# A change to a kernel

A Trainium2 kernel in raw Bass. Each change is traced through the code before it is run; then its result is given, and at the end why.

## The inputs

From the reference program:

~~~python
kernel_name = 'mk_prb_d1_jaxref_r4_01e920'
_drawn_inputs = setup_inputs
def setup_inputs(seed: int=0):
    np.random.seed(seed)
    _w = jnp.asarray
    def _L0_attn_setup():
        import jax, jax.numpy as jnp
        import numpy as np
        B, N, C = (2, 512, 256)
        H = 16
        D = C // H
        key = jax.random.key(seed)
        ks = jax.random.split(key, 5)
        s = 0.02
        return {'x': jax.random.normal(ks[0], (B, N, C), dtype=jnp.float32), 'qkv_w': jax.random.normal(ks[1], (C, 3 * C), dtype=jnp.float32) * s, 'qkv_b': jax.random.normal(ks[2], (3 * C,), dtype=jnp.float32) * s, 'proj_w': jax.random.normal(ks[3], (C, C), dtype=jnp.float32) * s, 'proj_b': jax.random.normal(ks[4], (C,), dtype=jnp.float32) * s}
    _L0_attn_in = _L0_attn_setup()
    def _L0_ffn_setup():
        import jax, jax.numpy as jnp
        import numpy as np
        DIM = 256
        HIDDEN = 768
        SCALE = 1.0 / 127.0
        def _dequant(w_int, dtype):
            return w_int.astype(dtype) * jnp.asarray(SCALE, dtype)
        key = jax.random.key(seed)
        k_x, k_g, k_u, k_d = jax.random.split(key, 4)
        x = jax.random.normal(k_x, (4, 512, DIM), dtype=jnp.float32)
        w_gate = jax.random.randint(k_g, (HIDDEN, DIM), -127, 128, dtype=jnp.int32)
        w_up = jax.random.randint(k_u, (HIDDEN, DIM), -127, 128, dtype=jnp.int32)
        w_down = jax.random.randint(k_d, (DIM, HIDDEN), -127, 128, dtype=jnp.int32)
        return {'x': x, 'w_gate': w_gate, 'w_up': w_up, 'w_down': w_down}
    _L0_ffn_in = _L0_ffn_setup()
    _d = {'L0_attn_x': _L0_attn_in['x'], 'L0_attn_qkv_w': _L0_attn_in['qkv_w'], 'L0_attn_qkv_b': _L0_attn_in['qkv_b'], 'L0_attn_proj_w': _L0_attn_in['proj_w'], 'L0_attn_proj_b': _L0_attn_in['proj_b'], 'L0_ffn_w_gate': _L0_ffn_in['w_gate'], 'L0_ffn_w_up': _L0_ffn_in['w_up'], 'L0_ffn_w_down': _L0_ffn_in['w_down']}
    _x0 = _d['L0_attn_x']
    _d['L0_attn_x'] = jax.random.normal(jax.random.fold_in(jax.random.key(seed), 1), (8, 512, 256), dtype=_x0.dtype)
    del _x0
    return _d
def setup_inputs(seed=0):
    import zlib
    import numpy as np
    out = dict(_drawn_inputs(seed))
    spreads = {}
    factors = {'L0_attn_qkv_w': 64.0,
     'L0_attn_qkv_b': 64.0,
     'L0_attn_proj_w': 64.0,
     'L0_attn_proj_b': 64.0}
    for name, (base, spread) in spreads.items():
        noise = np.random.default_rng([zlib.crc32(name.encode()), seed]).standard_normal(out[name].shape)
        drawn = base * np.exp(spread * noise) if base else spread * noise
        out[name] = jnp.asarray(drawn.astype(out[name].dtype))
    for name, factor in factors.items():
        out[name] = (out[name] * factor).astype(out[name].dtype)
    return out
~~~

## The kernel

This version passes the check below. Parts that the changes do not touch are left out, as marked.

~~~python
from contextlib import ExitStack
import concourse.bass as bass
from concourse import mybir
F32 = mybir.dt.float32
F32R = mybir.dt.float32r
I32 = mybir.dt.int32
ALU = mybir.AluOpType
ACT = mybir.ActivationFunctionType
AX_X = mybir.AxisListType.X
P = 128
ROWS = 8
TOK = 512
NT = TOK // P
C = 256
KC = C // P
HEADS = 16
HD = C // HEADS
HG = 4
NG = HEADS // HG
PAIRS = HEADS // 2
HID = 768
KH = HID // P
STEPS = NG * NT
# ... lines 24 to 27 left out
HALF = 64
STACK = 3 * HD
WITH_MAX = STACK + 2
CHUNK_BANKS = 3
WARM_UP = 8
SPREADS = 4
STACK_LOADS = 4
HIGH_AT = (0, 1)
HIGHS_IN_DRAM = (slice(0, 3, 2), slice(1, 3))
# ... lines 37 to 63 stand in the diff
    (2, 0, "wgate", 0, 1), (2, 0, "wgate", 1, 1), (2, 0, "wgate", 2, 1),
# ... lines 65 to 75 stand in the diff
    return True
def is_max(like, kind, i):
    return kind == "max"
# ... lines 79 to 102 stand in the diff
    def __init__(self, at, like):
        self.at, self.like = at, like
    def has(self, offset):
        return 0 <= self.like + offset < ROWS
def chunks_of(like):
# ... lines 108 to 118 left out
def count(row, which, chunk=None, kind=None, index=None):
    like = row.like
    mine = chunks_of(like)
    if chunk is None:
        (chunk,) = [c for c in mine if c[2:4] == (kind, index)]
    total = sum(which(r, *c[2:4]) for r in range(-1, like) for c in chunks_of(r))
    total += sum(which(like, *c[2:4]) for c in mine[:mine.index(chunk) + 1])
    return total + sum(which(0, *c[2:4]) for c in STEADY) * (row.at - like)
def chunk_named(like, kind, index):
    (chunk,) = [c for c in chunks_of(like) if c[2:4] == (kind, index)]
# ... lines 129 to 136 left out
    before = sum(len(halved_of(r)) for r in range(row.like)) + halved_of(row.like).index(chunk) + 1
# ... lines 138 to 140 left out
    for bank in chunk[5]:
        mine = chunks_of(row.like)
        for back in range(row.like + 2):
# ... lines 144 to 149 left out
def build(nc, x, qkv_w, qkv_b, proj_w, proj_b, w_gate, w_up, w_down, out):
# ... lines 151 to 156 left out
    with ExitStack() as ctx:
        def sb(name, shape, dt=F32):
            return ctx.enter_context(nc.sbuf_tensor(name, shape, dt))
        def ps(name, shape):
            return ctx.enter_context(nc.psum_tensor(name, shape, F32))
        def sem(name):
            return ctx.enter_context(nc.semaphore(name))
        w_qkv = [sb(f"w_qkv{i}", [P, KC, 3 * C], F32R) for i in "hl"]
        w_g = [sb(f"w_g{i}", [P, KC, HID], F32R) for i in "hl"]
        w_u = [sb(f"w_u{i}", [P, KC, HID], F32R) for i in "hl"]
        w_d = [sb(f"w_d{i}", [P, KH, C], F32R) for i in "hl"]
        w_p = [sb(f"w_p{i}", [P, KC, C], F32R) for i in "hl"]
# ... lines 169 to 173 left out
        xn = sb("xn", [P, NT, C])
# ... lines 175 to 181 left out
        xn_t = [sb(f"xn_t{i}", [P, KC, TOK], F32R) for i in "hl"]
        qk_parts = [sb(f"qk_parts{i}", [P, 2, 2, TOK], F32R) for i in range(KC)]
        ot_parts = sb("ot_parts", [P, KC, 2, TOK], F32R)
# ... lines 185 to 190 left out
        low_squares = sb("low_squares", [P, 3])
        all_exact = sb("all_exact", [1, 1], I32)
        o_blocks = sb("o_blocks", [P, TOK // 32, 2 * HD])
        inv_sum = sb("inv_sum", [P, TOK // 32])
# ... lines 195 to 200 stand in the diff
        resid = sb("resid", [P, NT, C])
        raw = probs[:, :, :, :].rearrange("p a h n -> p (a h n)")
        raw_qkv = raw[:, 0:KC * 3 * C].rearrange("p (k n) -> p k n", k=KC)
        raw_p = raw[:, KC * 3 * C:KC * 4 * C].rearrange("p (k n) -> p k n", k=KC)
# ... lines 205 to 212 left out
        dense = ps("dense", [P, CHUNK_BANKS, TOK])
# ... lines 214 to 233 left out
        w_low = sem("w_low")
        w_float = sem("w_float")
        squares_done = sem("squares_done")
# ... lines 237 to 248 left out
        ot_high = sem("ot_high")
        ot_low0 = sem("ot_low0")
        ot_low1 = sem("ot_low1")
# ... lines 252 to 258 left out
        dense_done = sem("dense_done")
        act_done = sem("act_done")
        act_free = sem("act_free")
        dve_free = sem("dve_free")
        split_high = sem("split_high")
        split_low = sem("split_low")
# ... lines 265 to 273 left out
        rstd_done = sem("rstd_done")
        xn_done = sem("xn_done")
        turn_done = sem("turn_done")
# ... lines 277 to 282 stand in the diff
                return None
            at = SLOTS * step + slot - delay
            for g in groups:
                for back in (0, 1):
# ... lines 287 to 290 left out
        def bank_of(chunk):
            banks = chunk[5]
# ... lines 293 to 295 left out
        def halves(x):
            return x.rearrange("p (h n) -> p h n", h=2)
        def wait_freed(engine, row, chunk, bank=None):
            if chunk[2] == "max":
                engine.wait_ge(max_low, count(row, is_max, chunk))
            elif freed_by_act(row.like, *chunk[2:4]) and (not in_parts(row.like, *chunk[2:4]) or bank == chunk[5][0]):
                engine.wait_ge(act_free, count(row, freed_by_act, chunk))
            else:
                engine.wait_ge(dve_free, count(row, freed_by_dve, chunk))
        def last_bank(t):
            return (dense[:, t, :] if t < CHUNK_BANKS else st_bank[:, 0, :])[:, 0:C]
        def chunks_at(row, step, slot):
            return [c for c in chunks_of(row.like) if c[:2] == (step, slot)]
        def splits_at(row, step, slot):
# ... lines 310 to 317 stand in the diff
                return [c for c in chunks_at(row, step, slot) if c[2] == "gate"]
            return [c for c in chunks_at(row, step, 0) if c[2] == "gate" and slot == 2]
        def ups_first(row, step, slot):
            ups = [c[3] for c in chunks_at(row, step, slot) if c[2] == "up"]
            return [c for c in chunks_of(row.like) if c[2] == "gate" and c[3] in ups]
        def hidden_at(row, step, slot):
            found = []
# ... lines 325 to 331 stand in the diff
            return count(row, lambda like, k, i: k == kind, kind=kind, index=index)
        def pair_ahead(row, step, half):
            s = step + LEAD
            if not 0 <= STEPS * row.like + s < STEPS * ROWS:
# ... lines 336 to 344 left out
        def of_row(row, offset):
            return Row(row.at + offset, row.like + offset)
# ... lines 347 to 370 left out
        def _(sp):
            def load_x(at):
                for q in range(NT):
                    sp.dma_start(xn[32 * q:32 * (q + 1), :, :], x_blocks[at, q]).then_inc(x_in, 16)
            def turn(at):
                sp.wait_ge(turn_done, KC * at)
                places = x_turned.rearrange("(b r) (q n) -> q r b n", r=32, q=NT)
                for q in range(NT):
                    sp.dma_start(places[q], xn[32 * q:32 * (q + 1), :, :].rearrange("p t c -> p (t c)").rearrange(
                        "p (b n) -> p b n", n=P)).then_inc(turned_out, 16)
                sp.wait_ge(turned_out, 16 * NT * at)
                sp.dma_start(xn_wide, x_turned.rearrange("(k p) n -> p k n", p=P)).then_inc(turned_in, 16)
            def raw_weight(n, dst, src):
                sp.dma_start(dst, src).then_inc(w_in[n], 16)
            def spread_heads(row, kind, i):
                to, which = (q_spread, 0) if kind == "q" else (k_spread, 1)
                mine = to[P * i:P * (i + 1)]
                if row.like == -1:
                    sp.wait_ge(act_done, count(row, first_on_act, kind=kind, index=i))
                else:
                    sp.wait_ge(split_high, len(SPLITS) * row.at + SPLITS.index((kind, i)) + 1)
                high = qk_parts[i][:, which, HIGH_AT[which], :].bitcast(F32)
                sp.dma_start(mine[:, HIGHS_IN_DRAM[which]],
                             high.unsqueeze(1).broadcast_to([P, 2, TOK])).then_inc(spread[i], 16)
                if row.like == -1:
                    sp.wait_ge(dve_free, count(row, freed_by_dve, kind=kind, index=i))
                else:
                    sp.wait_ge(split_low, len(SPLITS) * row.at + SPLITS.index((kind, i)) + 1)
                sp.dma_start(mine[:, LOW_IN_DRAM[which]],
                             qk_parts[i][:, which, 1 - HIGH_AT[which], :].bitcast(F32)).then_inc(spread[i], 16)
# ... lines 401 to 403 left out
            def load_stack(row, g):
# ... lines 405 to 408 left out
                for half in range(2):
                    for stack, parts in ((q_stack, q_spread), (k_stack, k_spread)):
                        both = parts[P * (g // 2):P * (g // 2 + 1)].rearrange("(p r e d) a n -> r e (d a) p n", p=2, r=2,
                                                                             e=2)[:, g % 2]
                        first = HALF * half
                        sp.dma_start(stack[first:first + STACK, 2 * g:2 * g + 2].bitcast(F32),
                                     both[half]).then_inc(stack_in[g], 16)
            def load_max(row, g):
                sp.wait_ge(bias_in, 16)
                sp.wait_ge(max_low, count(row, is_max, kind="max", index=g))
                for part in range(2):
                    at = STACK + part
                    sp.dma_start(q_stack[at:at + HALF + 1:HALF, 2 * g:2 * g + 2].bitcast(F32),
                                 max_t[part][:, :].bitcast(F32)).then_inc(max_in[g], 16)
# ... lines 423 to 429 stand in the diff
                if row.has(-1):
                    sp.wait_ge(bias_in, 16)
                    sp.wait_ge(out_done[half], 16 * row.at)
                sp.dma_start(resid[:, tiles, :], x_rows[row.at, :, tiles]).then_inc(resid_in[half], 16)
            def step(row):
                if row.like == -1:
                    for half in range(2):
                        tiles = slice(half * NT // 2, (half + 1) * NT // 2)
                        sp.dma_start(xn[:, tiles, :], x_rows[0, :, tiles]).then_inc(x0_in[half], 16)
# ... lines 439 to 450 left out
                    sp.dma_start(p_bias[:, :], proj_b.partition_broadcast(P)).then_inc(bias_in, 16)
                if row.like == 0:
                    sp.wait_ge(dense_done, count(Row(-1, -1), any_chunk, kind="wdown", index=2))
                    sp.dma_start(w_last, proj_w[P:2 * P]).then_inc(w_last_in, 16)
# ... lines 455 to 464 stand in the diff
                    store(row, 0)
                    store(row, 1)
                if row.has(1):
# ... lines 468 to 480 stand in the diff
                    load_stack(row, 1)
                elif row.has(1):
                    load_stack(row, 1)
                    spread_heads(row, "q", 1)
# ... lines 485 to 489 left out
                if row.like == -1:
                    load_stack(row, 2)
                    load_stack(row, 3)
# ... lines 493 to 498 stand in the diff
                    for tiles in (slice(0, 2), slice(2, 3), slice(3, 4)):
                        sp.wait_ge(last_added, tiles.stop)
                        sp.dma_start(out_rows[row.at - 1, :, tiles],
                                     resid[:, tiles, :]).then_inc(out_done[tiles.start // 2], 16)
                    sp.wait_ge(out_done[0], 16 * ROWS)
                    sp.wait_ge(out_done[1], 16 * (ROWS + 1))
            rows_of(sp, step)
        @block.gpsimd
        def _(pool):
# ... lines 508 to 540 left out
            def split_into_low(item, n):
                kind, i = item
                pool.wait_ge(split_high, n + 1)
                if kind == "xn":
                    both, high, low = xn_wide[:, i, :], xn_t[0][:, i, :], xn_t[1][:, i, :]
                else:
                    both = whole[:, WHOLE_AT[kind, i], :]
                    which = 0 if kind == "q" else 1
                    high, low = (qk_parts[i][:, which, at, :] for at in (HIGH_AT[which], 1 - HIGH_AT[which]))
                nc.gpsimd.tensor_tensor(low, both, high.bitcast(F32), ALU.subtract).then_inc(split_low, 1)
            def divide(row, g):
                pool.wait_ge(inv_done, NG * row.at + g + 1)
                if NG * row.like + g > 1:
                    pool.wait_ge(ot_done, 2 * row.at + g // 2)
# ... lines 555 to 560 stand in the diff
                nc.gpsimd.tensor_tensor(ot_parts[:, i, 1, :], ot[:, :], ot_parts[:, i, 0, :].bitcast(F32),
                                        ALU.subtract).then_inc((ot_low0, ot_low1)[i], 1)
            def step(row):
# ... lines 564 to 570 left out
                for s in range(STEPS):
                    for slot in range(SLOTS):
                        if row.has(0) and (s, slot) in RESID_AT:
# ... lines 574 to 576 left out
                            for t in range(2 * half, 2 * half + 2):
                                nc.gpsimd.tensor_tensor(resid[:, t, :], resid[:, t, :], p_bias[:, :],
                                                        ALU.add).then_inc(resid_ready, 1)
                        if left_at(row, s, slot, DIVIDE):
                            divide(*left_at(row, s, slot, DIVIDE))
                        if left_at(row, s, slot, LOW, (1, 3)):
# ... lines 583 to 588 stand in the diff
                            hidden_product(row, chunk)
                        averaged = averaged_at(row, s, slot)
# ... lines 591 to 595 left out
        def _(act):
# ... lines 597 to 608 left out
            def take(row, chunk):
                _, _, kind, i, offset, _ = chunk
                bank = halves(dense[:, chunk[5][0], :]) if in_parts(row.like, kind, i) else bank_of(chunk)
# ... lines 612 to 625 left out
                elif kind == "v":
                    if row.has(0):
                        if row.like > 0 or i == 0:
                            act.wait_ge(dve_free, count(Row(row.at - 1 + (i == 0), row.like - 1 + (i == 0)), freed_by_dve,
                                                        kind="v", index=1 - i))
                        nc.scalar.activation(halves(v_part[:, :]), bank, ACT.Copy).then_inc(act_free, 1)
                        return
                    act.wait_ge(v_ones_ready, 1)
# ... lines 634 to 639 stand in the diff
                        act.wait_ge(max_in[(i - 1) % NG], 32 * (row.at + (1 if i else 0) + offset))
                    nc.scalar.activation(max_t[0][:, :], places, ACT.Copy).then_inc(max_high, 1)
                elif kind == "gate":
                    if number(Row(row.like, row.like), kind, i) > 2:
# ... lines 644 to 646 left out
                elif kind == "up":
                    if number(Row(row.like, row.like), kind, i) > 2:
                        act.wait_ge(hid_product, number(row, kind, i) - 2)
                    nc.scalar.activation(halves(hid[:, i % 2, :]), bank, ACT.Copy,
                                         scale=0.5 * QUANT ** 3).then_inc(act_free, 1)
                else:
                    w, cols = weight_place(kind, i)
                    nc.scalar.activation(w[0][cols], bank, ACT.Copy).then_inc(act_done, 1)
            def split_into_high(row, item, n):
# ... lines 656 to 662 stand in the diff
                    both = whole[:, WHOLE_AT[kind, i], :]
                    which = 0 if kind == "q" else 1
# ... lines 665 to 679 stand in the diff
                if row.has(-1):
                    act.wait_ge(dense_done, count(row, any_chunk, kind="proj", index=1))
                nc.scalar.activation(ot_parts[:, i, 0, :], ot[:, :], ACT.Copy).then_inc(ot_high, 1)
            def hidden_high(row, chunk):
                m = chunk[3]
                act.wait_ge(hid_product, number(row, "up", m))
                nc.scalar.activation(hid_t[0][:, m, :], gated[:, m % 2, :], ACT.Copy).then_inc(hid_high, 1)
            def step(row):
                if row.like == -1:
                    split_high_of_weights(0, w_qkv[0][:, :, 0:C], raw_qkv[:, :, 0:C])
                for s in range(STEPS):
                    for slot in range(SLOTS):
                        if row.has(0) and slot in (0, 2):
                            exp(row, s, slot // 2)
                        for item, n in splits_at(row, s, slot):
# ... lines 695 to 702 stand in the diff
                            if row.like == -1 and chunk[2:4] == ("xn", 1):
# ... lines 704 to 711 stand in the diff
                        for r, chunk in hidden_at(row, s, slot):
                            hidden_high(r, chunk)
            rows_of(act, step)
        @block.vector
        def _(dve):
            def statistics(t):
                nc.vector.bn_stats(stats[:, t, :], xn[:, t, :]).then_inc(stats_done, 1)
# ... lines 719 to 739 left out
            def take(row, chunk):
                _, _, kind, i, offset, _ = chunk
                bank = bank_of(chunk)
                if first_on_act(row.like, kind, i):
                    dve.wait_ge(act_done, count(row, first_on_act, chunk))
                else:
                    dve.wait_ge(dense_done, count(row, any_chunk, chunk))
                if kind == "xn":
                    nc.vector.tensor_tensor(halves(xn_t[1][:, i, :]), bank, halves(xn_t[0][:, i, :].bitcast(F32)),
                                            ALU.subtract).then_inc(dve_free, 1)
                elif kind in ("q", "k"):
                    which = 0 if kind == "q" else 1
                    high = HIGH_AT[which]
                    nc.vector.scalar_tensor_tensor(halves(qk_parts[i][:, which, 1 - high, :]), bank,
                                                   qk_bias[:, KC * which + i:KC * which + i + 1],
                                                   halves(qk_parts[i][:, which, high, :].bitcast(F32)),
                                                   ALU.add, ALU.subtract).then_inc(dve_free, 1)
# ... lines 757 to 767 stand in the diff
                    w, cols = weight_place(kind, i)
                    nc.vector.tensor_tensor(w[1][cols], bank, w[0][cols].bitcast(F32),
                                            ALU.subtract).then_inc(dve_free, 1)
            def split_maxima(row, chunk):
                dve.wait_ge(max_high, count(row, is_max, chunk))
                nc.vector.tensor_tensor(max_t[1][:, :], dense[0:HG * NT, chunk[5][0], 0:P], max_t[0][:, :].bitcast(F32),
# ... lines 774 to 781 stand in the diff
                    nc.vector.tensor_tensor(v_ones[:, 2 * i:2 * i + 2, :, 0:HD], part.rearrange(apart, t=2, d=HD),
                                            v_part[:, :].rearrange(apart, t=2, d=HD), ALU.add).then_inc(dve_free, 1)
                else:
                    place = whole[:, WHOLE_AT[kind, i], :]
                    nc.vector.tensor_tensor(place, part, place, ALU.add).then_inc(dve_free, 1)
            def leave(row, g):
                dve.wait_ge(pv_done, STEPS * row.at + NT * (g + 1))
# ... lines 789 to 862 left out
            def step(row):
                if row.like == -1:
# ... lines 865 to 871 left out
                    split_low(1, w_qkv[1][:, :, 0:C], raw_qkv[:, :, 0:C], w_qkv[0][:, :, 0:C])
                for s in range(STEPS):
                    for slot in range(SLOTS):
                        measured = measured_at(row, s, slot)
# ... lines 876 to 889 stand in the diff
                                split_maxima(row, chunk)
                        if measured and measured[0] == 0:
                            dve.wait_ge(x_in, 16 * NT * measured[1])
                        if measured:
                            statistics(measured[0])
                        if averaged is not None:
# ... lines 896 to 909 left out
        def _(pe):
            SPLIT = ((0, 0), (1, 0), (0, 1))
# ... lines 912 to 947 left out
            def probs_v(row, s):
# ... lines 949 to 957 left out
                for j in range(HG):
                    done = nc.tensor.matmul(o_bank[32 * j:32 * (j + 1), :], v_ones[:, kt, 8 * (g // 2) + 2 * j + g % 2, :],
                                            probs[:, (s - 1) % 2, j, :], start=kt == 0, stop=kt == NT - 1,
                                            tile_position=(0, 32 * j))
                done.then_inc(pv_done, 1)
            def product(bank, stationary, moving, tiles, parts=SPLIT, moving_low=None):
                for n, (a, b) in enumerate(parts):
                    if b == 1 and moving_low is not None:
                        pe.wait_ge(dve_free, moving_low)
                    for k in range(tiles):
                        done = nc.tensor.matmul(bank, stationary(a, k), moving(b, k), start=n == 0 and k == 0,
# ... lines 969 to 972 left out
            def half_product(spec, swap, some=slice(None)):
                banks, stationary, moving, terms = spec
                for n, (a, b, k) in list(enumerate(terms))[some]:
                    for r in range(2):
                        h = (r + swap) % 2
                        rows = slice(HALF * r, HALF * (r + 1))
                        done = nc.tensor.matmul(banks[h], stationary(h, a, k)[rows], moving(h, b, k)[rows],
                                                start=swap == 0 and n == 0, stop=swap == 1 and n == len(terms) - 1,
                                                tile_position=(HALF * r, 0))
                return done
            def product_in_parts(row, chunk, last):
# ... lines 984 to 1010 stand in the diff
            def terms_of(parts, tiles):
                return [(a, b, k) for a, b in parts for k in range(tiles)]
            def wait_banks(row, chunks):
                for chunk in chunks:
                    for r, user, bank in users_before(row, chunk):
                        if user not in chunks or r.like != row.like:
                            wait_freed(pe, r, user, bank)
            def chunk_before(row, chunk, exact):
                _, _, kind, i, offset, _ = chunk
                bank = dense[:, chunk[5][0], :]
# ... lines 1021 to 1024 left out
                if kind in ("q", "k"):
# ... lines 1026 to 1030 left out
                    low = count(row, freed_by_dve, kind="xn", index=1) if kind == "q" and i == 0 else None
                    return product(bank, lambda a, k: w_qkv[a][:, k, base:base + P],
                                   lambda b, k: xn_t[b][:, k, :], KC, moving_low=low)
                if kind == "v":
                    for u in range(2):
                        done = product(bank[:, C * u:C * (u + 1)], lambda a, k: xn_t[a][:, k, tile(2 * i + u)],
# ... lines 1037 to 1057 left out
            def transposed_rows(bank, i):
                for t in range(NT):
                    done = nc.tensor.transpose(bank[:, tile(t)], xn[:, t, tile(i)], ident[:, :])
                return done
            def chunk_products(row, chunk, exact):
                _, _, kind, i, offset, _ = chunk
                wait_banks(row, [chunk])
                if kind == "max":
                    pe.wait_ge(max_done, 2 * NT * (NG * (row.at + offset) + i + 1))
                    done = nc.tensor.transpose(dense[0:HG * NT, chunk[5][0], 0:P],
                                               neg_max[:, i % 2, :, :].rearrange("p r n -> p (r n)"), ident[:, :])
                else:
                    done = chunk_before(row, chunk, exact)
# ... lines 1071 to 1073 left out
            def spec_of(row, chunk, exact):
                _, _, kind, i, offset, _ = chunk
                made = made_together(row, chunk)
                if len(made) == 2:
                    banks = [dense[:, c[5][0], :] for c in made]
                else:
                    banks = [dense[:, b, 0:TOK // 2] for b in chunk[5]]
                if kind == "up":
                    return (banks, lambda h, a, k: (w_u, w_g)[h][a][:, k, tile(i)], lambda h, b, k: xn_t[b][:, k, :],
                            terms_of(STATIONARY_EXACT if exact else SPLIT, KC))
# ... lines 1084 to 1091 stand in the diff
                    product_in_parts(row, chunk, 0)
                    return
# ... lines 1094 to 1102 stand in the diff
                    if part == 2:
                        product_in_parts(row, chunk, 1).then_inc(dense_done, 1)
                    return
                spec = spec_of(row, chunk, exact)
# ... lines 1107 to 1113 left out
                done = half_product(spec, 1, some)
# ... lines 1115 to 1139 left out
            def sum_squares():
                pe.wait_ge(p_bias_ready, 1)
                pe.wait_ge(squares_done, 3)
                for n in range(3):
                    done = nc.tensor.matmul(o_bank[0:1, 0:1], minus_half[:, 0:1], low_squares[:, n:n + 1],
# ... lines 1145 to 1149 left out
            def chunks(row, s, slot, exact):
                for chunk in chunks_at(row, s, slot):
                    if row.like == -1 or chunk[2] == "max":
                        chunk_products(row, chunk, exact)
                    if row.like == -1 and chunk[2:4] == ("xn", 1):
                        stay_busy(8)
                    if row.like == -1 and chunk[2:4] == ("wdown", 2):
                        project_v_bias()
                    if row.like == -1 and chunk[2:4] == DECISION_AFTER:
                        sum_squares()
            def long_product(chunk):
                return chunk[2] == "down"
            def product_at(row, s):
                found = [c for c in products_of(row.like) if c[0] == s]
# ... lines 1164 to 1170 stand in the diff
                    if here:
                        end_product(row, here, exact, 0)
                    if row.has(0):
                        scores_t(row, s, 0)
                    if here:
                        end_product(row, here, exact, 1)
                    if pair_ahead(row, s, 0):
# ... lines 1178 to 1183 stand in the diff
                        project_first_half()
                    if 0 < STEPS * row.like + s <= STEPS * ROWS:
                        probs_v(row, s)
# ... lines 1187 to 1233 left out
~~~

## The check

Each version is built for the chip and then run in the instruction-level simulator with its race detector on. The run must end, and the outputs must be finite and agree with the reference within bounds. A version can fail by a data race, a semaphore race, a deadlock, NaN or inf, wrong values, a read of memory that it has not written, or a refusal by the build. The simulator fills memory that was never written with NaN and refuses most reads of bytes that still belong to an earlier tile.

## Change 1, to the kernel above

~~~diff
--- before.py
+++ after.py
@@ -37,27 +37,27 @@
 LOW_IN_DRAM = (1, 0)
 BUSY_AFTER_LAST = 6
 STEADY = [
-    (0, 0, "up", 4, 0, (2,)), (0, 0, "gate", 4, 0, (0,)),
-    (1, 0, "v", 1, 0, (1, 2)),
-    (2, 0, "up", 5, 0, (1,)), (2, 0, "gate", 5, 0, (0,)), (2, 1, "max", 1, 0, (2,)),
-    (3, 0, "proj", 0, -1, (1, 2)),
-    (4, 0, "proj", 1, -1, (0, 1)),
-    (5, 0, "q", 0, 1, (2, 1)),
-    (6, 0, "k", 0, 1, (0, 2)), (6, 1, "max", 2, 0, (1,)),
-    (7, 0, "q", 1, 1, (1, 0)),
-    (8, 0, "k", 1, 1, (1, 2)),
-    (9, 0, "down", 0, 0, (0, 1)),
-    (10, 0, "down", 1, 0, (1, 2)), (10, 1, "max", 3, 0, (0,)),
-    (11, 0, "up", 0, 1, (1,)), (11, 0, "gate", 0, 1, (0,)),
-    (12, 0, "up", 1, 1, (2,)), (12, 0, "gate", 1, 1, (1,)),
-    (13, 0, "up", 2, 1, (0,)), (13, 0, "gate", 2, 1, (2,)),
-    (14, 0, "up", 3, 1, (1,)), (14, 0, "gate", 3, 1, (0,)), (14, 1, "max", 0, 1, (2,)),
-    (15, 0, "v", 0, 1, (2, 1)),
+    (0, 0, "up", 5, 0, (0,)), (0, 0, "gate", 5, 0, (1,)),
+    (1, 0, "v", 1, 0, (2, 0)),
+    (2, 0, "proj", 0, -1, (2, 1)), (2, 0, "max", 1, 0, (0,)),
+    (3, 0, "proj", 1, -1, (0, 2)),
+    (4, 0, "q", 0, 1, (1, 0)),
+    (5, 0, "k", 0, 1, (1, 2)),
+    (6, 0, "q", 1, 1, (1, 0)), (6, 0, "max", 2, 0, (2,)),
+    (7, 0, "k", 1, 1, (1, 2)),
+    (8, 0, "down", 0, 0, (0, 1)),
+    (9, 0, "down", 1, 0, (1, 2)),
+    (10, 0, "up", 0, 1, (1,)), (10, 0, "gate", 0, 1, (0,)), (10, 0, "max", 3, 0, (2,)),
+    (11, 0, "up", 1, 1, (2,)), (11, 0, "gate", 1, 1, (1,)),
+    (12, 0, "up", 2, 1, (0,)), (12, 0, "gate", 2, 1, (2,)),
+    (13, 0, "up", 3, 1, (1,)), (13, 0, "gate", 3, 1, (0,)),
+    (14, 0, "up", 4, 1, (2,)), (14, 0, "gate", 4, 1, (1,)), (14, 0, "max", 0, 1, (0,)),
+    (15, 0, "v", 0, 1, (0, 2)),
 ]
-ENDS = {"proj": (6, 0), "up": (0, 1)}
+ENDS = {"up": (0, 1)}
 PART_TERMS = 6
 TOGETHER = {("up", i): ("gate", i) for i in range(KH)}
-IN_PARTS = tuple((kind, i) for kind in "vqk" for i in range(2))
+IN_PARTS = tuple((kind, i) for kind in ("v", "q", "k", "proj") for i in range(2))
 WPREP = ("wgate", "wup", "wdown")
 FIRST_IN_ORDER = [
     (0, 0, "xn", 0, 1), (0, 0, "xn", 1, 1), (1, 0, "q", 0, 1), (1, 2, "k", 0, 1),
@@ -65,11 +65,12 @@
     (3, 0, "wup", 0, 1), (3, 0, "wup", 1, 1), (3, 0, "wup", 2, 1),
     (4, 0, "wdown", 0, 1), (4, 0, "wdown", 1, 1), (4, 0, "wdown", 2, 1),
     (5, 0, "q", 1, 1), (6, 0, "k", 1, 1),
-    (7, 0, "gate", 0, 1), (7, 2, "up", 0, 1),
-    (10, 2, "gate", 1, 1), (11, 2, "up", 1, 1),
-    (12, 2, "gate", 2, 1), (13, 2, "up", 2, 1), (13, 2, "max", 0, 1),
-    (14, 2, "gate", 3, 1),
-    (15, 0, "up", 3, 1), (15, 2, "v", 0, 1),
+    (7, 0, "gate", 0, 1),
+    (10, 1, "up", 0, 1), (10, 2, "gate", 1, 1),
+    (11, 1, "up", 1, 1), (11, 2, "gate", 2, 1),
+    (12, 1, "up", 2, 1), (12, 2, "gate", 3, 1),
+    (13, 1, "up", 3, 1), (13, 2, "gate", 4, 1),
+    (14, 1, "max", 0, 1), (14, 2, "up", 4, 1), (15, 1, "v", 0, 1),
 ]
 FIRST = [c + ((n % CHUNK_BANKS,),) for n, c in enumerate(FIRST_IN_ORDER)]
 def any_chunk(like, kind, i):
@@ -79,24 +80,25 @@
 def in_parts(like, kind, i):
     return like >= 0 and (kind, i) in IN_PARTS
 def freed_by_act(like, kind, i):
-    return kind in ("v", "up") or like >= 0 and kind in ("q", "k")
+    return kind in ("v", "up") or like >= 0 and kind in ("q", "k", "proj")
 def freed_by_dve(like, kind, i):
     return in_parts(like, kind, i) or kind != "max" and not freed_by_act(like, kind, i)
 def first_on_act(like, kind, i):
     return kind == "gate" or like == -1 and kind in ("xn", "q", "k") + WPREP
 SPLITS = (("xn", 0), ("xn", 1), ("q", 0), ("k", 0), ("q", 1), ("k", 1))
 WHOLE_AT = {item: n % 2 for n, item in enumerate(SPLITS)}
-SQUARES_AFTER = ("gate", 1)
-DECISION_AFTER = ("max", 0)
-STATS_AT = ((5, 1), (6, 1), (7, 1), (10, 1))
-AVERAGE_AT = (10, 2)
-RESID_AT = ((8, 0), (9, 2))
+SQUARES_AFTER = (("wdown", 2), ("k", 1), ("max", 0))
+DECISION_AFTER = ("v", 0)
+STATS_AT = ((4, 1), (5, 1), (6, 1), (7, 1))
+AVERAGE_AT = (7, 2)
+RESID_AT = ((7, 0), (7, 1))
 ROW1_STATS_AT = ((4, 2), (5, 1), (5, 2), (6, 1))
-ROW1_AVERAGE_AT = (7, 2)
-TURN_AT = ((14, 1), (15, 1))
+ROW1_AVERAGE_AT = (13, 2)
+TURN_AT = ((12, 1), (13, 1))
 ROW1_TURN_AT = ((0, 1), (0, 2))
-TOKENS_SPLIT_AT = ((3, 1), (3, 2))
+TOKENS_SPLIT_AT = ((2, 2), (3, 1))
 HIGH_DELAY = 5
+FIRST_HIGH_DELAY = 2
 SLOTS = 3
 LEAVE, INVERT, DIVIDE, RETURN, HIGH, LOW = 1, 2, 2, 4, 5, 5
 class Row:
@@ -195,6 +197,7 @@
         o_norm = sb("o_norm", [P, TOK // 32, 2, HD])
         ot = sb("ot", [P, TOK])
         v_part = sb("v_part", [P, TOK])
+        p_part = sb("p_part", [P, KC, TOK])
         gated = sb("gated", [P, 2, TOK])
         hid = sb("hid", [P, 2, TOK])
         hid_t = [sb(f"hid_t{i}", [P, KH, TOK], F32R) for i in "hl"]
@@ -277,6 +280,7 @@
         turned_out = sem("turned_out")
         turned_in = sem("turned_in")
         resid_ready = sem("resid_ready")
+        projected = sem("projected")
         block = ctx.enter_context(nc.Block())
         def left_at(row, step, slot, delay, groups=range(NG)):
             if row.like == ROWS:
@@ -310,8 +314,8 @@
             if row.like == -1:
                 return []
             items = [("xn", n) for n in range(KC) if (step, slot) == TOKENS_SPLIT_AT[n] and row.has(0) and row.has(1)]
-            if slot == 2:
-                items += [c[2:4] for c in chunks_at(row, step, 0) if c[2:4] in SPLITS]
+            if slot == 1:
+                items += [c[2:4] for c in chunks_at(row, step - 1, 0) if c[2:4] in SPLITS]
             return [(item, len(SPLITS) * row.at + SPLITS.index(item)) for item in items]
         def gates_at(row, step, slot):
             if row.like == -1:
@@ -325,7 +329,7 @@
             for back in (1, 0):
                 r = Row(row.at - back, row.like - back)
                 if -1 <= r.like <= ROWS:
-                    before = SLOTS * (STEPS * back + step) + slot - HIGH_DELAY
+                    before = SLOTS * (STEPS * back + step) + slot - (FIRST_HIGH_DELAY if r.like < 0 else HIGH_DELAY)
                     found += [(r, c) for c in chunks_of(r.like) if c[2] == "up" and SLOTS * c[0] + c[1] == before]
             return found
         def number(row, kind, index):
@@ -423,7 +427,7 @@
             def store(row, half):
                 tiles = slice(half * NT // 2, (half + 1) * NT // 2)
                 sp.wait_ge(bias_in, 16)
-                sp.wait_ge(dve_free, count(row, freed_by_dve, kind="proj", index=half))
+                sp.wait_ge(projected, KC * (row.at - 1) + half + 1)
                 sp.dma_start(out_rows[row.at - 1, :, tiles], resid[:, tiles, :]).then_inc(out_done[half], 16)
             def load_resid(row, half):
                 tiles = slice(half * NT // 2, (half + 1) * NT // 2)
@@ -455,10 +459,10 @@
                 if row.like == -1:
                     sp.wait_ge(dense_done, count(row, any_chunk, kind="xn", index=1))
                     load_x(1)
-                elif row.has(1):
-                    turn(row.at + 1)
-                    if row.has(2):
-                        load_x(row.at + 2)
+                elif row.has(2):
+                    if row.like == 0:
+                        turn(1)
+                    load_x(row.at + 2)
                 if row.has(0):
                     load_max(row, 1)
                 if row.has(0) and row.has(-1):
@@ -468,13 +472,14 @@
                     spread_heads(row, "q", 0)
                 if row.has(0):
                     load_resid(row, 0)
+                    load_resid(row, 1)
+                if row.has(1):
+                    spread_heads(row, "k", 0)
+                if row.has(0):
                     load_max(row, 2)
                 if row.has(1):
-                    spread_heads(row, "k", 0)
                     heads_spread(row, 0)
                     load_stack(row, 0)
-                if row.has(0):
-                    load_resid(row, 1)
                 if row.like == -1:
                     spread_heads(row, "q", 1)
                     spread_heads(row, "k", 1)
@@ -493,6 +498,8 @@
                     load_max(row, 0)
                 elif row.has(1):
                     load_stack(row, 2)
+                    if row.has(2):
+                        turn(row.at + 2)
                     load_max(row, 0)
                     load_stack(row, 3)
                 if row.like == ROWS:
@@ -555,6 +562,13 @@
                 nc.gpsimd.tensor_tensor(o_norm[:, :, g % 2, :], o_blocks[:, :, 0:HD],
                                         inv_sum[:, :].unsqueeze(2).broadcast_to([P, TOK // 32, HD]),
                                         ALU.mult).then_inc((even_divided, odd_divided)[g % 2], 1)
+            def add_projection(row, chunk):
+                i = chunk[3]
+                pool.wait_ge(act_free, count(row, freed_by_act, chunk))
+                pool.wait_ge(dve_free, count(row, freed_by_dve, chunk))
+                both = resid[:, 2 * i:2 * i + 2, :]
+                nc.gpsimd.tensor_tensor(both, p_part[:, i, :].rearrange("p (t c) -> p t c", t=2), both, ALU.add
+                                        ).then_inc(projected, 1)
             def attention_low(row, g):
                 i = g // 2
                 pool.wait_ge(ot_high, 2 * row.at + i + 1)
@@ -583,6 +597,9 @@
                             attention_low(*left_at(row, s, slot, LOW, (1, 3)))
                         for item, n in splits_at(row, s, slot):
                             split_into_low(item, n)
+                        for chunk in chunks_at(row, s, 0) if slot == 2 else ():
+                            if chunk[2] == "proj":
+                                add_projection(row, chunk)
                         for r, chunk in hidden_at(row, s, slot):
                             hidden_low(r, chunk)
                         for chunk in gates_at(row, s, slot) if row.has(0) else ups_first(row, s, slot):
@@ -634,6 +651,10 @@
                     nc.scalar.activation(v_ones[:, 2 * i:2 * i + 2, :, 0:HD],
                                          bank.rearrange("p t (h d) -> p t h d", d=HD),
                                          ACT.Copy).then_inc(act_free, 1)
+                elif kind == "proj":
+                    if row.like > 1:
+                        act.wait_ge(projected, KC * (row.at - 2) + i + 1)
+                    nc.scalar.activation(halves(p_part[:, i, :]), bank, ACT.Copy).then_inc(act_free, 1)
                 elif kind == "max":
                     places = dense[0:HG * NT, chunk[5][0], 0:P]
                     if count(Row(row.like, row.like), is_max, chunk) > 1:
@@ -656,7 +677,7 @@
                 kind, i = item
                 if kind == "xn":
                     act.wait_ge(turned_in, 16 * (row.at + 1))
-                    act.wait_ge(dense_done, count(row, any_chunk, kind="gate", index=KH - 1))
+                    act.wait_ge(dense_done, count(row, any_chunk, kind="v", index=1))
                     both, high = xn_wide[:, i, :], xn_t[0][:, i, :]
                 else:
                     wait_freed(act, row, chunk_named(row.like, kind, i))
@@ -665,15 +686,16 @@
                     high = qk_parts[i][:, which, HIGH_AT[which], :]
                     act.wait_ge(spread[i], 16 * SPREADS * (row.at + 1))
                 nc.scalar.activation(high, both, ACT.Copy).then_inc(split_high, 1)
-            def square_lows():
-                act.wait_ge(dve_free, count(Row(-1, -1), freed_by_dve, kind="wdown", index=2))
-                act.wait_ge(w_low, 3)
-                for n, w in enumerate((w_g, w_u, w_d)):
-                    if n:
-                        act.wait_ge(squares_done, n)
-                    low = w[1][:, :, :].rearrange("p k n -> p (k n)").bitcast(F32)
-                    nc.scalar.activation(raw[:, 0:KH * C], low, ACT.Square,
-                                         accum_out=low_squares[:, n:n + 1]).then_inc(squares_done, 1)
+            def square_lows(n):
+                kind, w = (("wgate", w_g), ("wup", w_u), ("wdown", w_d))[n]
+                act.wait_ge(dve_free, count(Row(-1, -1), freed_by_dve, kind=kind, index=2))
+                if n == 0:
+                    act.wait_ge(w_low, 2)
+                else:
+                    act.wait_ge(squares_done, n)
+                low = w[1][:, :, :].rearrange("p k n -> p (k n)").bitcast(F32)
+                nc.scalar.activation(raw[:, 0:KH * C], low, ACT.Square,
+                                     accum_out=low_squares[:, n:n + 1]).then_inc(squares_done, 1)
             def attention_high(row, g):
                 i = g // 2
                 act.wait_ge(ot_done, 2 * row.at + i + 1)
@@ -695,8 +717,8 @@
                             split_into_high(row, item, n)
                         if left_at(row, s, slot, HIGH, (1, 3)):
                             attention_high(*left_at(row, s, slot, HIGH, (1, 3)))
-                        for chunk in chunks_at(row, s, slot):
-                            if chunk[2] not in ("gate", "proj", "down"):
+                        for chunk in sorted(chunks_at(row, s, slot), key=lambda c: c[2] != "max"):
+                            if chunk[2] not in ("gate", "down"):
                                 take(row, chunk)
                             if row.like == -1 and chunk[2] == "gate":
                                 take(row, chunk)
@@ -704,8 +726,8 @@
                                 split_high_of_weights(0, w_qkv[0][:, :, C:3 * C], raw_qkv[:, :, C:3 * C])
                             if row.like == -1 and chunk[2:4] == ("wdown", 2):
                                 split_high_of_weights(1, w_p[0][:, :, :], raw_p)
-                            if row.like == -1 and chunk[2:4] == SQUARES_AFTER:
-                                square_lows()
+                            if row.like == -1 and chunk[2:4] in SQUARES_AFTER:
+                                square_lows(SQUARES_AFTER.index(chunk[2:4]))
                         if row.has(0):
                             for chunk in gates_at(row, s, slot):
                                 take(row, chunk)
@@ -757,11 +779,8 @@
                 elif kind == "gate":
                     part = halves(gated[:, i % 2, :])
                     nc.vector.scalar_tensor_tensor(part, part, 1.0, bank, ALU.add, ALU.mult).then_inc(dve_free, 1)
-                elif kind in ("down", "proj"):
-                    if kind == "down":
-                        dve.wait_ge(resid_ready, NT * row.at + 2 * i + 2)
-                    else:
-                        dve.wait_ge(dve_free, count(of_row(row, -1), freed_by_dve, kind="down", index=i))
+                elif kind == "down":
+                    dve.wait_ge(resid_ready, NT * row.at + 2 * i + 2)
                     both = resid[:, 2 * i:2 * i + 2, :]
                     nc.vector.tensor_tensor(both, bank, both, ALU.add).then_inc(dve_free, 1)
                 else:
@@ -774,8 +793,15 @@
                                         ALU.subtract).then_inc(max_low, 1)
             def add_part(row, chunk):
                 _, _, kind, i, _, _ = chunk
+                part = dense[:, chunk[5][1], :]
+                if kind == "proj":
+                    dve.wait_ge(dense_done, count(row, any_chunk, chunk))
+                    dve.wait_ge(dve_free, count(of_row(row, -1), freed_by_dve, kind="down", index=i))
+                    both = resid[:, 2 * i:2 * i + 2, :]
+                    nc.vector.tensor_tensor(both, part.rearrange("p (t c) -> p t c", t=2), both, ALU.add
+                                            ).then_inc(dve_free, 1)
+                    return
                 dve.wait_ge(act_free, count(row, freed_by_act, chunk))
-                part = dense[:, chunk[5][1], :]
                 if kind == "v":
                     dve.wait_ge(pv_done, STEPS * row.at + (STEPS - 2 if i == 0 else 0))
                     apart = "p (t h d) -> p t h d"
@@ -876,14 +902,12 @@
                         averaged = averaged_at(row, s, slot)
                         if averaged is not None:
                             statistics_done(averaged)
-                        for chunk in chunks_at(row, s, slot):
-                            if chunk[2] == "proj":
-                                take(row, chunk)
                         if slot in (0, 2) and pair_ahead(row, s, slot // 2):
                             maxima(row, s, slot // 2)
                         for chunk in chunks_at(row, s, slot):
                             if chunk[2] == "down":
                                 take(row, chunk)
+                        for chunk in chunks_at(row, s, 0) if slot == 2 else ():
                             if in_parts(row.like, *chunk[2:4]):
                                 add_part(row, chunk)
                             if chunk[2] == "max":
@@ -984,27 +1008,38 @@
                 _, _, kind, i, _, _ = chunk
                 if kind == "v":
                     terms = [(h, a, b, k) for h in range(2) for a, b in SPLIT for k in range(KC)]
+                elif kind == "proj":
+                    terms = [(h, a, b, k) for k in range(KC) for a, b in ((0, 0), (0, 1), (1, 0)) for h in range(2)]
                 else:
                     terms = [(0, a, b, k) for a, b in SPLIT for k in range(KC)]
                 base = (0 if kind == "q" else C) + P * i
-                n = len(SPLITS) * row.at + SPLITS.index(("xn", 1)) + 1
+                of_each = [[t for t in terms if t[0] == h] for h in range(2)]
+                n = len(SPLITS) * row.at + 1
                 cut = len(terms) - len(terms) // PART_TERMS
                 for at in range(cut, len(terms)) if last else range(cut):
                     h, a, b, k = terms[at]
-                    if (kind, i) == ("q", 0) and k == 0 and (a, b) == (0, 0):
-                        pe.wait_ge(split_high, n)
-                    if (kind, i) == ("q", 0) and k == 0 and (a, b) == (0, 1):
-                        pe.wait_ge(split_low, n)
+                    if (kind, i) == ("q", 0) and (a, b) == (0, 0):
+                        pe.wait_ge(split_high, n + k)
+                    if (kind, i) == ("q", 0) and (a, b) == (0, 1):
+                        pe.wait_ge(split_low, n + k)
+                    if (kind, i, h) == ("proj", 0, 0) and (a, b) == (0, 0):
+                        pe.wait_ge(ot_low0, row.at)
+                        pe.wait_ge(ot_high, 2 * row.at - 1 + k)
+                    if (kind, i, h) == ("proj", 0, 0) and (a, b, k) == (1, 0, 1):
+                        pe.wait_ge(ot_low1, row.at)
                     for r in range(2):
                         rows = slice(HALF * r, HALF * (r + 1))
-                        if kind == "v":
+                        if kind in ("v", "proj"):
                             bank = dense[:, chunk[5][r], C * h:C * (h + 1)]
-                            stationary, moving = xn_t[a][rows, k, tile(2 * i + h)], w_qkv[b][rows, k, 2 * C:3 * C]
+                            if kind == "v":
+                                stationary, moving = xn_t[a][rows, k, tile(2 * i + h)], w_qkv[b][rows, k, 2 * C:3 * C]
+                            else:
+                                stationary, moving = ot_parts[rows, k, a, tile(2 * i + h)], w_p[b][rows, k, :]
                         else:
                             bank = dense[:, chunk[5][r], :]
                             stationary, moving = w_qkv[a][rows, k, base:base + P], xn_t[b][rows, k, :]
-                        done = nc.tensor.matmul(bank, stationary, moving, start=(a, b, k) == (0, 0, 0),
-                                                stop=(a, b, k) == (*SPLIT[-1], KC - 1), tile_position=(HALF * r, 0))
+                        done = nc.tensor.matmul(bank, stationary, moving, start=terms[at] == of_each[h][0],
+                                                stop=terms[at] == of_each[h][-1], tile_position=(HALF * r, 0))
                 return done
             def tile(t):
                 return slice(P * t, P * (t + 1))
@@ -1084,8 +1119,6 @@
                 if kind == "down":
                     return (banks, lambda h, a, k: hid_t[a][:, k, tile(2 * i + h)], lambda h, b, k: w_d[b][:, k, :],
                             terms_of(MOVING_EXACT if exact else SPLIT, KH))
-                return (banks, lambda h, a, k: ot_parts[:, k, a, tile(2 * i + h)], lambda h, b, k: w_p[b][:, k, :],
-                        terms_of(SPLIT, KC))
             def begin_product(row, chunk, exact):
                 wait_banks(row, made_together(row, chunk))
                 if in_parts(row.like, *chunk[2:4]):
@@ -1094,9 +1127,6 @@
                 if chunk[2:4] == ("down", 0):
                     pe.wait_ge(hid_high, KH * (row.at + 1))
                     pe.wait_ge(hid_low, KH * (row.at + 1))
-                elif chunk[2:4] == ("proj", 0):
-                    pe.wait_ge(ot_low0, row.at)
-                    pe.wait_ge(ot_low1, row.at)
                 half_product(spec_of(row, chunk, exact), 0).then_inc(half_made, 1)
             def end_product(row, chunk, exact, part):
                 if in_parts(row.like, *chunk[2:4]):
@@ -1164,7 +1194,8 @@
                 return found[0] if found else None
             def step(row, exact):
                 for s in range(STEPS):
-                    chunks(row, s, 0, exact)
+                    if row.like == -1:
+                        chunks(row, s, 0, exact)
                     here = product_at(row, s)
                     if here and s == 0:
                         begin_product(row, here, exact)
@@ -1178,6 +1209,8 @@
                         scores(row, s, 0)
                     if here:
                         end_product(row, here, exact, 2)
+                    if row.has(0):
+                        chunks(row, s, 0, exact)
                     if after_scores(row, s):
                         scores_t(row, s, 1)
                     if row.like == ROWS and s == 0:
~~~

### Trace

1. Hunks in order.
- `STEADY` is rescheduled: every chunk gets a new step or new banks, and "proj" moves to (2,0) and (3,0). `ENDS` loses "proj"; `IN_PARTS` gains "proj".
- `FIRST_IN_ORDER` gets new slots, a new order and the entries ("gate", 4) and ("up", 4); the new order and entries change the banks `n % 3`.
- `freed_by_act` gains "proj" for `like >= 0`. `SQUARES_AFTER`, `DECISION_AFTER`, the `STATS`/`AVERAGE`/`RESID`/`TURN`/`TOKENS` places and `FIRST_HIGH_DELAY` change.
- New buffer `p_part` [P, 2, 512] fp32, 4 KiB a partition; new semaphore `projected`.
- `splits_at` moves to slot 1 of the next step; `hidden_at` uses the new delay.
- SP: `store` waits on `projected`; the order of `turn`, `load_x`, `load_resid`, `load_max` and `spread_heads` changes.
- Pool: `add_projection` writes `resid`.
- ACT: `take` copies "proj" to `p_part`; the "xn" split waits on "v" 1; `square_lows(n)` is split in three; maxima are taken first.
- DVE: "proj" moves from `take` to `add_part`.
- PE: `product_in_parts` makes "proj", with new `terms`, waits and start/stop; the old spec and its waits are removed; `chunks` moves to the end of the part-2 work.

2. `resid` ordering. For a row r ≥ 1, DVE waits `dense_done` of the chunk and `dve_free` of "down" of row r-1, then adds the second bank into `resid`. Pool then waits `act_free` and `dve_free` of the same chunk and adds `p_part`, incrementing `projected`. For r = 1, i = 0 the store waits for `KC * 0 + 0 + 1` = 1; i = 1 waits for 2; for r = 7, 13 and 14. Pool increments twice a row in that order. `load_resid` follows with `out_done[half] >= 16 * row.at`. The read-modify-write chain is ordered by these lines.

3. Is `p_part` overwritten early? ACT waits `projected >= KC * (row.at - 2) + i + 1` for `row.like > 1`. For r = 6, i = 0 this is 9, the first consumption by row 5. For r = 7, i = 1 it is 12, which is row 6's second. The first write at r = 1 precedes the first Pool read through `act_free`. Closed by this wait for rows 6 and 7; in the Fori rows `row.like` is 1 and it is not issued, so there the order comes from ACT's waits on later Pool increments such as `split_low`. The Pool operands are SBUF only, so the GpSimd ban on PSUM is kept.

4. Can "proj" read `ot_parts` before it is made? For r = 1, k = 0: `ot_low0 >= 1`, `ot_high >= 1`; k = 1: `ot_high >= 2`. The attention halves of row 0 raise `ot_high` to 1 and 2. The low part of k = 1 is read only by `(1, 0, 1)`, before which stands `ot_low1 >= 1`. For r = 7: 7, 13 and 14, then 7. `i = 1` follows on the same queue. With 12 terms, `cut` is 10, so that last wait falls in the last part, before index 10. The counts agree.

5. The token waits. `n = 6 * row.at + 1`; "q" 0 waits `split_high` for n + k, that is 1 and 2 in row 0, matching "xn" 0 and 1 as the first two of `SPLITS`. `split_low` likewise. A per-k wait suffices, since each term reads only its own k.

6. Start flags in `product_in_parts`. Question: with h in the innermost place, do two groups stay open in one bank? The bank is `dense[:, chunk[5][r], C * h:C * (h + 1)]`: for a given r, h = 0 takes columns 0 to 255 and h = 1 takes 256 to 511 of the same 2 KiB bank, on all 128 partitions. The terms are now `for k ... for a, b ... for h`, so the list starts:
   - at 0: (h 0, a 0, b 0, k 0), equal to `of_each[0][0]`: start true.
   - at 1: (h 1, 0, 0, 0), equal to `of_each[1][0]`: start true.
   - at 2: (h 0, 0, 1, 0): start false.
   - at 3: (h 1, 0, 1, 0): start false.
   
   The Trainium skill's PSUM page states that a first-matmul flag clears the written bits of the whole 2 KiB bank over the quadrants written, and that a matmul without it overwrites where the bit is clear.

   By hand for r = 1, chunk ("proj", 0), banks (2, 1). At 0, bank 2 columns 0:256 receive the k = 0 high-by-high product of rows 0 to 63, and the bits are set. At 1, columns 256:512 are started: bank 2's bits are all cleared, and those of 256:512 are set. At 2, columns 0:256 find clear bits: the high-by-low product replaces the high-by-high product. Later terms add. Bank 1, for r = 1 of the inner loop, goes the same way.

   So for h = 0 the k = 0 high-by-high term is lost in both banks, on every schedule, because PE matmuls run in program order.

7. Does anything rescue it? The "v" terms keep h outermost, so its group for h = 0 is finished before h = 1 starts; that form is sound. The "down" product uses a separate bank for each h (`dense[:, b, 0:TOK // 2] for b in chunk[5]`), also sound. Only "proj" interleaves. Middle chunks (r = 4) and the last steady ones (r = 7), i = 0 and 1, repeat the loss. The last row uses `project_first_half` and its own banks, partly left out.

8. Size. The lost term is roughly half of the projection's contraction for token tiles `2 * i`, and the projection weights are scaled by 64. It is the main product, not a rounding remainder. On a chip the output of those tiles in the rows projected this way would be finite and grossly off.

9. Is something met earlier? `square_lows(0)` overwrites `raw[:, 0:1536]`, which is `raw_qkv`; `raw_p` starts at 1536, so `w_low >= 2` is enough if the qkv parts are the first two increments; that order is partly left out. `squares_done` reaches 3 after ("max", 0) at (14, 1), before `sum_squares` at ("v", 0), (15, 1): no cycle there.

10. SP turn order: row 0 does `turn(1)`, `load_x(2)`, and later `turn(2)`; row 1 does `load_x(3)`, and later `turn(3)`. Each `turn` waits `turned_out` before it ends, so `load_x` does not overtake a read of `xn`. The row-0 token split at (2, 2) waits `turned_in >= 16`, given by `turn(1)`.

11. PE makes "proj" before "max" at step 2, while ACT takes the maximum first; both have been issued by PE without needing ACT's copy between them, since their banks (2, 1) and 0 differ. Whether the maxima need a later score half depends on `LEAD` and `pair_ahead`, which are left out; no cycle shows in the printed lines.

12. Weighing: the certain fault is step 6, met on every schedule and giving finite wrong outputs on a chip. A deadlock or a race through unseen lines is only possible. The forecast is that the run ends and the comparison with the reference fails.

Verdict before the run: it gives wrong values (chance of passing: 4 in 100).

### Result

The version deadlocked.

~~~text
DeadlockException: Deadlock detected!
simulate(): machine quiescent with 12 timeline(s) still parked — deadlock:
  Core 0: PE waits for DVE, DVE waits for PE.
  The program has branches, so an instruction said to be still to come may never run.
  Core 0: PE is stuck at I-3014 (EventSemaphore, just before kernel.py:1003): max_low (Sem166) is 0 and must be >= 1. DVE I-2004 (TensorTensor, kernel.py:792) would add 1, but comes 11 instructions after I-1983, where DVE is stuck; 14 more instructions would add to it.
  Core 0: DVE is stuck at I-1983 (TensorReduce, kernel.py:760): s_done (Sem141) is 12 and must be >= 13. PE I-3036 (Matmult, kernel.py:969) would add 1, but comes 19 instructions after I-3014, where PE is stuck; 231 more instructions would add to it.
  Core 0: ACT is stuck at I-963 (EventSemaphore, just before kernel.py:624): st_done (Sem139) is 0 and must be >= 1. PE I-3026 (Matmult, kern
~~~

## Trying a fix

PE is at the `half_product` of ("up", 5) in row 0. Bank 0 was last used by the first row's ("max", 0), entry 24 of `FIRST_IN_ORDER`, so `wait_freed` asks `max_low` for 1. DVE awaits `s_done` 13, which PE would add later. The missing increment belonged to row -1: there ("max", 0) stands at (14, 1), but the changed DVE loop reads only `chunks_at(row, s, 0)`, so `split_maxima` is never issued for it. The named I-2004 is a later row's. ACT's line, cut in print, starves behind PE. Row -1 must take chunks at their own slots; steady rows keep slot 2. Step 6's start flags are a separate fault, mended too: h outermost, as for "v", finishes one group before the other clears the bank's bits.

~~~diff
--- before.py
+++ after.py
@@ -908,5 +908,5 @@
                             if chunk[2] == "down":
                                 take(row, chunk)
-                        for chunk in chunks_at(row, s, 0) if slot == 2 else ():
+                        for chunk in chunks_at(row, s, slot) if row.like == -1 else chunks_at(row, s, 0) if slot == 2 else ():
                             if in_parts(row.like, *chunk[2:4]):
                                 add_part(row, chunk)
@@ -1010,5 +1010,5 @@
                     terms = [(h, a, b, k) for h in range(2) for a, b in SPLIT for k in range(KC)]
                 elif kind == "proj":
-                    terms = [(h, a, b, k) for k in range(KC) for a, b in ((0, 0), (0, 1), (1, 0)) for h in range(2)]
+                    terms = [(h, a, b, k) for h in range(2) for k in range(KC) for a, b in ((0, 0), (0, 1), (1, 0))]
                 else:
                     terms = [(0, a, b, k) for a, b in SPLIT for k in range(KC)]
~~~

`split_maxima` now follows ACT's copy at (14, 1) in row -1 and gives the first `max_low`, so PE enters row 0 and the counts agree again. With h outermost, each "proj" half is complete before the next start. Its `ot_low1` wait moves from index 10 to 5, into the first part, which already waits for the second `ot_high`; a cycle there is unlikely. Races in later rows, which the deadlock hid, remain the main risk. Chance of passing: 66 in 100.

The patched version passed the check.

The run confirms that with both hunks the program ends and its outputs agree; the patched version was not run on a chip. The DVE hunk cures the deadlock. No run had the DVE hunk without the h-outermost hunk, so it is not proven that the check needs the latter. The h-outermost hunk gives up some lateness: `ot_low1` is now awaited in the first part.

## Why change 1 failed

The rule comes from the code: a wait needs enough increments from instructions that can run without the waiting engine getting past that wait. Before the change, the DVE loop over `chunks_at(row, s, slot)` protected these lines: it called `split_maxima` at whatever slot a table gave the chunk, prologue included. A chip would hang too, since the prologue's increment is missing and the later ones stand behind DVE's own wait for PE; the Trainium skill's hang page names unsatisfiable semaphore waits as a usual cause.

The trace in hindsight. No step visited the DVE loop head `for chunk in chunks_at(row, s, 0) if slot == 2 else ():`. Step 1 reduced that hunk to "proj" moving to `add_part` and missed that "max" fell under the new head as well. Step 11 then looked only at the steady maximum of step 2 and found that "no cycle shows in the printed lines". That finding is false. Step 9 had itself placed the prologue's ("max", 0) at (14, 1), but neither step checked whether a loop over slot-0 chunks still visits it; a count of splits against `wait_freed` would have given 0 against 1.

Step 12's ranking and its forecast that the run ends are thereby wrong: row 0 stalls before any "proj" is made.

Step 6's fault agrees with the code and the PSUM page's zero-region rule, but no run reached it in its unmended form. The patched version does not have it.

To carry over. When a per-chunk handler moves under a loop with a fixed slot, list every schedule table's entries of that kind, prologue included, and check that each is still visited. Then compare the increments emitted with the first wait that counts them.
